# A change to a kernel

A Trainium2 kernel in raw Bass. Each change is traced through the code before it is run; then its result is given, and at the end why.

## The kernel

This version passes the check below. Parts that the changes do not touch are left out, as marked.

~~~python
from contextlib import ExitStack
from collections import namedtuple
import numpy as np
import concourse.bass as bass
from concourse import mybir
ALU = mybir.AluOpType
ACT = mybir.ActivationFunctionType
F32 = mybir.dt.float32
BF16 = mybir.dt.bfloat16
F32R = mybir.dt.float32r
I32 = mybir.dt.int32
U8 = mybir.dt.uint8
AX_X = mybir.AxisListType.X
P = 128
EPS = 1e-5
Step = namedtuple("Step", "half par of")
def before(s, n):
    v = s.par - n
    return Step(s.half + v // s.of, v % s.of, s.of)
def number(s):
    return s.half * s.of + s.par
def need(eng, sem, per, s, k):
    base = per * s.par + k + 1
    if not isinstance(s.half, int):
        eng.wait_ge(sem, s.half * (s.of * per) + base)
    elif s.of * per * s.half + base > 1:
        eng.wait_ge(sem, s.of * per * s.half + base)
def start_at_one(eng, sems):
    for s in sems:
        eng.sem_inc(s, 1)
def build_program(nc, x, wq, wk, wv, wo, wg1, wg2, norm_w, centroids_t, ln_g, ln_b, w1_t, b1, w2_t, b2, out):
    NSEQ, T, D = x.shape
    G1 = wg1.shape[1]
    E = b2.shape[0]
    F = w1_t.shape[1] // (E * (D // P))
    TJ = T // P
    DC = D // P
# ... lines 38 to 40 left out
    N = NSEQ * T
    NT = N // P
    TILES = NT + E - 1
    TS = TILES + 1
    LEVELS = 7
# ... lines 46 to 57 stand in the diff
            return ctx.enter_context(nc.sbuf_tensor(name, shape, dt))
        def sem(name):
            return ctx.enter_context(nc.semaphore(name))
        W2_ALL = E * FC * D
        W2_LATE = W2_ALL // 2
        PHASE1_AB = W2_ALL + 19712
        ARENA = PHASE1_AB + 9232
# ... lines 65 to 67 left out
        class Layout:
            def __init__(self, at, end):
                self.at, self.end = at, end
            def take(self, n):
                self.at += n
                assert self.at <= self.end, (self.at, self.end)
                return arena[:, self.at - n:self.at]
            def take_rounded(self, name, n):
                self.take(n)
                return nc.alloc_sbuf_tensor_at(name, [P, n], F32R, offset=arena_at + 4 * (self.at - n))[:, :]
        w2_sb = arena[:, 0:W2_ALL]
        lay = Layout(0, W2_LATE)
# ... lines 80 to 90 left out
        lay = Layout(W2_ALL, PHASE1_AB)
# ... lines 92 to 105 left out
        lay = Layout(PHASE1_AB, ARENA)
        o_sb = lay.take(TJ * D)
        o_t = lay.take(DC * T)
        x_res = lay.take(TJ * D)
# ... lines 110 to 115 stand in the diff
        w1_now = [lay3.take(DC * F) for _ in range(SLOTS)]
        lay3 = Layout(PHASE1_AB, ARENA)
# ... lines 118 to 148 stand in the diff
        ones = sb("ones", [P, P], F32)
        masks = sb("masks", [P, LEVELS * NCH * HALF], U8)
        y_out = [k_mix[i // 2][:, i % 2 * D:(i % 2 + 1) * D] for i in range(SLOTS)]
# ... lines 152 to 173 stand in the diff
        var_eps = {n: sb(f"{n}_vareps", [P, (2 if n == "u" else 1) * TJ], F32) for n in "xou"}
        rstd = {n: sb(f"{n}_rstd", [P, (2 if n == "u" else 1) * TJ], F32) for n in "xou"}
        shift = {n: sb(f"{n}_shift", [P, (2 if n == "u" else 1) * TJ], F32) for n in "xou"}
        neg_mean = {n: sb(f"{n}_neg_mean", [P, TJ], F32) for n in "xou"}
        base_scale = sb("base_scale", [P, TJ], F32)
        bank_a = [ctx.enter_context(nc.psum_tensor(f"bank_a{i}", [P, 512], F32)) for i in range(2)]
        bank_l = [ctx.enter_context(nc.psum_tensor(f"bank_l{i}", [P, 512], F32)) for i in range(2)]
        bank_b = [ctx.enter_context(nc.psum_tensor(f"bank_b{i}", [P, 512], F32)) for i in range(2)]
        bank_c = [ctx.enter_context(nc.psum_tensor(f"bank_c{i}", [P, 512], F32)) for i in range(2)]
# ... lines 183 to 200 left out
        s_const = sem("constants_ready")
# ... lines 202 to 206 left out
        s_ve = {n: sem(f"{n}_var_eps") for n in "xou"}
        s_rstd = {n: sem(f"{n}_rstd_ready") for n in "xou"}
        s_shift = {n: sem(f"{n}_shift_ready") for n in "xou"}
        s_neg = {n: sem(f"{n}_neg_mean_ready") for n in "xou"}
        s_bscale = sem("base_scale_ready")
# ... lines 212 to 214 left out
        s_tp = sem("xn_transposed")
        s_xnt = sem("xnt_high_ready")
        s_xlo = sem("xnt_low_ready")
        s_kz = sem("kz_done")
# ... lines 219 to 221 left out
        s_qz = sem("qz_done")
        s_qs = sem("q_sigmoid_ready")
        s_q = sem("q_ready")
        s_vg = sem("v_gate_done")
        s_v = sem("v_ready")
        s_gate = sem("gate_ready")
        s_qk = sem("qk_ready")
        s_tree = sem("decay_tree")
        s_q0 = sem("q0_ready")
        s_dz = sem("diag_summed")
        s_at0 = sem("attn_diag_set")
        s_lev = sem("level_scores")
# ... lines 234 to 236 left out
        s_k7 = sem("k_transposed")
        s_kt = sem("k_tok_ready")
        s_kv = sem("kv_done")
        s_state = sem("state_ready")
        s_o = sem("o_done")
        s_og = sem("o_gated")
        s_on = sem("on_ready")
        s_ot = sem("on_transposed")
        s_ont = sem("ont_ready")
        s_y = sem("proj_done")
        s_x1 = sem("x1_ready")
        s_t2 = sem("x1_transposed")
        s_x1t = sem("x1t_ready")
        s_affz = sem("aff_done")
        s_best = sem("best_ready")
        s_aff = sem("aff_ready")
# ... lines 253 to 265 stand in the diff
        s_h = sem("h_done")
        s_hb = sem("h_biased")
        s_hr = sem("h_ready")
# ... lines 269 to 275 stand in the diff
            return buf.rearrange("p (j d) -> p j d", d=w)
        def tree(buf, l):
            n = H * T
            at = 0 if l == 0 else 2 * n - (2 * n >> l)
# ... lines 280 to 286 left out
        PAIR = 4 * P
# ... lines 288 to 292 left out
        def chunk(buf, h, c, which):
            at = (h * TJ // 2 + c // 2) * PAIR + which[c % 2]
# ... lines 295 to 321 left out
        def need_apart(eng, sem, per, s, k):
            need(eng, sem, per, s, k)
            eng.sem_inc(s_held, 1)
        def column(buf, t):
# ... lines 326 to 341 stand in the diff
                a = Step(i // 2, i % 2, 2)
                step(a if i < NSEQ else None, before(a, 1) if 0 < i <= NSEQ else None, before(a, 2) if i > 1 else None,
                     before(a, -1) if i + 1 < NSEQ else None)
            for i in range(NSEQ + 2):
                at(i)
        def rounds(eng, turn):
            for i in range(SLOTS):
                turn(Step(0, i, SLOTS))
            with eng.Fori(1, LAST - 1) as r:
                for i in range(SLOTS):
                    turn(Step(r, i, SLOTS))
            for i in range((LAST - 1) * SLOTS, TILES):
                turn(Step(i // SLOTS, i % SLOTS, SLOTS))
        def exists(t):
            return not isinstance(t.half, int) or number(t) < TILES
        @block.sync
        def _(sp):
# ... lines 359 to 374 left out
            def step(a, b, c, nxt):
# ... lines 376 to 381 left out
                if b is not None:
                    need_apart(sp, s_x1, 2, b, 0)
                    sp.dma_start(tiles(x_res), seq_rows(x_t, b)).then_inc(s_xres, 16)
                if c is not None:
# ... lines 386 to 388 left out
                    sp.dma_start(seq_rows(rows_t, c), tiles(row_sb, RW)).then_inc(s_row_out, 16)
            pipeline(sp, step)
            need(sp, s_y, 2, Step(NSEQ // 2 - 1, 1, 2), 2)
            sp.wait_ge(s_row_out, 16 * NSEQ + 16)
            sp.dma_start(b2_sb, b2.rearrange("e f -> (e f)").partition_broadcast(P)).then_inc(s_b2, 16)
            def turn(t):
                p = t.par
# ... lines 396 to 406 stand in the diff
                made += 1
                ins.then_inc(s_setup, 1)
                pool.wait_ge(s_setup, made)
            own(pool.memset(ident[:, :], 0.0))
            own(pool.affine_select(out=ident[:, :], in_=ident[:, :], compare_op=ALU.not_equal, fill=1.0, base=0,
                                   pattern=[[-1, P]], channel_multiplier=1))
            pool.memset(minus_half[:, :], -0.5)
            own(pool.memset(ones[:, :], 1.0))
# ... lines 415 to 420 stand in the diff
                for side in range(2):
                    pool.wait_ge(s_setup, made + 1 + side * 2 * LEVELS)
                    for l in range(LEVELS):
                        h = 2 ** l
                        for odd in range(2):
                            at = (2 * l + odd) * HALF
                            view = mask_f[:, at:at + HALF].rearrange("p (n h) -> p n h", h=h)
                            sign = -1 if side else 1
                            pool.affine_select(out=view, in_=view, compare_op=ALU.is_ge, fill=0.0,
                                               base=(1 + odd) * h - 1 if side else -odd * h,
                                               pattern=[[-sign * 2 * h, HALF // h], [0, h]],
                                               channel_multiplier=sign).then_inc(s_setup, 1)
                pool.wait_ge(s_setup, made + 1 + 4 * LEVELS)
                pool.sem_inc(s_mask, 1)
            def norm(n, s):
# ... lines 436 to 442 left out
                pool.tensor_tensor(shift[n][:, :], neg_mean[n][:, :], rstd[n][:, :], ALU.mult).then_inc(s_shift[n], 1)
            def double_norm(s):
                need_apart(pool, s_mom["u"], TJ, s, TJ)
                pool.tensor_scalar(neg_mean["u"][:, :], mom["u"][:, :, 0], -1.0, None, ALU.mult).then_inc(s_neg["u"], 1)
                pool.tensor_scalar(var_eps["u"][:, 0:TJ], mom["u"][:, :, 1], EPS, None, ALU.add).then_inc(s_ve["u"], 1)
                pool.tensor_scalar(var_eps["u"][:, TJ:2 * TJ], mom["u"][:, :, 1], 1.0 + EPS, EPS * EPS, ALU.mult,
                                   ALU.add).then_inc(s_ve["u"], 1)
                need(pool, s_ve["u"], 2, s, 2)
                pool.tensor_tensor(rstd["u"][:, :], var_eps["u"][:, :], minus_half[:, :], ALU.pow).then_inc(s_rstd["u"], 1)
                need(pool, s_rstd["u"], 1, s, 1)
                need(pool, s_neg["u"], 1, s, 1)
                pool.tensor_tensor(shift["u"][:, :].rearrange("p (two j) -> p two j", two=2),
# ... lines 455 to 464 stand in the diff
                    need(pool, s_aff, 1, c, 0)
                    double_norm(c)
                if nxt is not None:
# ... lines 468 to 472 left out
                if a is not None:
# ... lines 474 to 477 left out
                    pool.tensor_tensor(queries(kq[a.par]), q_raw.rearrange("p (m s) -> p m s", s=2 * P),
                                       tree(dec, 0).rearrange("p (m s) -> p m s", s=2 * P), ALU.mult).then_inc(s_q0, 1)
                    need(pool, s_k, H, a, H)
                    need(pool, s_dz, H, a, 0)
                    pool.tensor_tensor(split_chunks(qk), split_chunks(q_raw), keys(kq[a.par]), ALU.mult).then_inc(s_qk, 1)
                    need(pool, s_state, 5, before(a, 2), 5)
                    for l in range(1, LEVELS + 1):
                        if l > 1:
                            need(pool, s_tree, LEVELS, a, l - 1)
                        two = tree(dec, l - 1).rearrange("p (n two) -> p n two", two=2)
                        pool.tensor_tensor(tree(dec, l), two[:, :, 0], two[:, :, 1], ALU.mult).then_inc(s_tree, 1)
# ... lines 489 to 529 stand in the diff
        def _(act):
            start_at_one(act, [s_mix, s_xn, s_f, s_on, s_xnt, s_k, s_qs, s_v, s_gate, s_kt, s_ont, s_x1t, s_alpha, s_zn, s_base, s_xl, s_hr])
            act.dma_start(wg1_sb.rearrange("p (c n) -> p c n", c=DC), wg1.rearrange("(c p) n -> p c n", p=P)).then_inc(s_wvg, 16)
# ... lines 533 to 616 left out
                def of(s, f, *args):
                    if s is not None:
                        f(s, *args)
# ... lines 620 to 670 left out
            act.wait_ge(s_w1t, 1)
            copy(wg1_t, bank_b[1][:, 0:DC * P]).then_inc(s_w1tc, 1)
            act.wait_ge(s_w12, 1)
# ... lines 674 to 680 stand in the diff
                need(act, s_h, 2, before(t, 2), 2)
                for i in range(DC):
                    act.activation(xl_t[t.par % 2][:, i * P:(i + 1) * P], bank_b[0][:, i * P:(i + 1) * P], ACT.Identity,
                                   bias=b_col[:, bass.ds(e * DC + i, 1)], scale=g_col[:, bass.ds(e * DC + i, 1)]).then_inc(s_xl, 1)
# ... lines 685 to 690 left out
            def turn(t):
                relu(t)
                if exists(before(t, -2)):
                    gains(before(t, -2))
            act.wait_ge(s_row_out, 16 * NSEQ + 16)
            gains(Step(0, 0, SLOTS))
            gains(Step(0, 1, SLOTS))
# ... lines 698 to 704 stand in the diff
                    need(pe, s_q0, 1, b, 1)
                need(pe, s_mix, 2 * H * LEVELS, b, 2 * (H * l + h + 1))
                need(pe, s_pick, 2 * LEVELS, b, 2 * max(l - 1, 0))
# ... lines 708 to 710 left out
                ins.then_inc(s_lev, 1)
            def transposes(a, i):
# ... lines 713 to 716 left out
                m.then_inc(s_tp, 1)
# ... lines 718 to 781 left out
            def outputs(b, half, between=None):
                need(pe, s_pick, 2 * LEVELS, b, 2 * LEVELS)
                need(pe, s_state, 5, b, 5)
                for c in (2 * half, 2 * half + 1):
                    for h in range(H):
# ... lines 787 to 793 left out
                        if (c % 2, h) == (1, H - 1):
                            m.then_inc(s_o, 1)
                        if between is not None:
                            between(2 * (c * H + h))
                            between(2 * (c * H + h) + 1)
            def o_transposes(c, i):
                if i == 0:
# ... lines 801 to 806 stand in the diff
                m.then_inc(s_ot, 1)
            def out_proj(c, half, j):
                need(pe, s_ont, DC, c, DC)
# ... lines 810 to 813 left out
                if j == 1:
                    m.then_inc(s_y, 1)
            def x1_transposes(c):
                need(pe, s_x1, 2, c, 2)
                for i in range(DC):
                    for j in range(TJ):
                        m = pe.transpose(bank_c[i][:, j * P:(j + 1) * P], tiles(x1)[:, j, i * P:(i + 1) * P], ident[:, :])
                    m.then_inc(s_t2, 1)
            def affinity(c, n):
                j, i = n // DC, n % DC
                if n == 0:
                    need(pe, s_x1t, DC, c, DC)
                m = pe.matmul(bank_c[0][:, j * E:(j + 1) * E], x1_t[:, i * T + j * P:i * T + (j + 1) * P],
# ... lines 827 to 832 stand in the diff
                        f(s, *args)
                if b is not None and isinstance(b.half, int) and number(b) == 0:
                    pe.wait_ge(s_wo, DC)
# ... lines 836 to 876 left out
                if a is None:
                    of(b, outputs, 0)
                    of(b, outputs, 1)
# ... lines 880 to 885 stand in the diff
                    outputs(b, 0, None if c is None else lambda n: affinity(c, n))
# ... lines 887 to 906 stand in the diff
                need(pe, s_xl, DC, t, 0)
                for i in range(DC):
                    m = pe.transpose(bank_b[0][:, i * P:(i + 1) * P], gathered[p][:, i * P:(i + 1) * P], ident[:, :])
                m.then_inc(s_zt, 1)
            def up(t):
                need(pe, s_xl, DC, t, DC)
                pe.wait_ge(s_w1[t.par], t.half * 16 + 16)
                for k in range(FC):
# ... lines 915 to 919 left out
                    if k % 4 == 3:
                        m.then_inc(s_h, 1)
            def down(t):
# ... lines 923 to 925 left out
                for k in range(FC):
                    if k % 4 == 0:
                        need(pe, s_hr, 2, t, k // 4 + 1)
# ... lines 929 to 935 stand in the diff
            pe.wait_ge(s_w2, 16 * E)
            def turn(t):
                if exists(before(t, -1)):
                    up(before(t, -1))
                if exists(before(t, -2)):
                    z_transposes(before(t, -2))
                down(t)
            rounds(pe, turn)
# ... lines 944 to 950 stand in the diff
            def moments(n, s):
                need(dve, s_shift[n], 1, s, 0)
                for j in range(TJ):
# ... lines 954 to 958 left out
            def x_stats(a):
                dve.wait_ge(s_x[a.par], a.half * 16 + 16)
# ... lines 961 to 974 left out
            def pick(b, l):
# ... lines 976 to 979 left out
                for odd in range(2):
# ... lines 981 to 983 left out
                    dve.copy_predicated(picked(attn_t[b.par], l, odd), mask, scores.rearrange("p m (n h) -> p m n h", h=2 ** l)).then_inc(s_pick, 1)
            def attn_diagonal(a, h):
                need(dve, s_o, 2, before(a, 2), 2)
                need(dve, s_dz, H, a, h + 1)
                dve.tensor_tensor(attn_t[a.par][:, h * T:(h + 1) * T].rearrange("p (n t) -> p n t", t=P),
                                  bank_a[h][:, :].rearrange("p (n t) -> p n t", t=P),
                                  ident[:, :].unsqueeze(1).broadcast_to([P, TJ, P]), ALU.mult).then_inc(s_at0, 1)
# ... lines 991 to 1003 stand in the diff
                dve.scalar_tensor_tensor(out=cent, in0=bank_c[0][:, 0:E].unsqueeze(1).broadcast_to([P, DC, E]), scalar=-1.0 / D,
                                         in1=cent, op0=ALU.mult, op1=ALU.add).then_inc(s_cent, 1)
            def decays(a, h):
                need(dve, s_f, H, a, h + 1)
                f = tree(decay[a.par], 0)[:, h * T:(h + 1) * T]
                dve.scalar_tensor_tensor(out=f, in0=f, scalar=0.5, in1=f, op0=ALU.is_equal,
                                         op1=ALU.subtract).then_inc(s_f0, 1)
            def q_mult(a, h):
                need(dve, s_qs, H, a, h + 1)
                dve.tensor_tensor(q_raw[:, h * T:(h + 1) * T], bank_a[h][:, :], q_raw[:, h * T:(h + 1) * T],
                                  ALU.mult).then_inc(s_q, 1)
# ... lines 1015 to 1047 left out
            def step(a, b, c, nxt):
                def of(s, f, *args):
                    if s is not None:
                        f(s, *args)
# ... lines 1052 to 1058 left out
                    if l == 0:
                        of(a, xn_low_part, 1)
                def first_half(b):
                    gating(b, 0)
# ... lines 1063 to 1068 stand in the diff
                    moments("o", c)
                for l in range(1, LEVELS):
                    level(l)
                if b is None and a is not None:
                    dve.wait_ge(s_whigh, 1)
                    dve.tensor_tensor(wk_low, wk_sb, wk_high, ALU.subtract).then_inc(s_wlow, 1)
                    dve.wait_ge(s_whigh, 2)
                    dve.tensor_tensor(wq_low, wq_sb, wq_high, ALU.subtract).then_inc(s_wlow, 1)
# ... lines 1077 to 1083 left out
                if a is None:
                    of(b, states)
                    of(b, first_half)
                    of(b, gating, 1)
                    if b is not None:
                        need(dve, s_og, 2, b, 2)
# ... lines 1090 to 1095 stand in the diff
                of(a, decays, 1)
                of(a, q_mult, 0)
                of(b, states)
                of(a, q_mult, 1)
                if b is not None and c is None:
                    centre()
# ... lines 1102 to 1107 stand in the diff
                    dve.wait_ge(s_mask, 1)
                    dve.tensor_copy(masks[:, :].rearrange("p (l m s) -> p l m s", m=PAIRS, s=HALF),
                                    mask_f.rearrange("p (l s) -> p l s", s=HALF).unsqueeze(2).broadcast_to([P, 2 * LEVELS, PAIRS, HALF])).then_inc(s_mask, 1)
                    dve.wait_ge(s_mask, 2)
            x_stats(Step(0, 0, 2))
            dve.wait_ge(s_vghigh, 1)
            dve.tensor_tensor(vg_half(wvg_low, 0), wv_sb, vg_half(wvg_high, 0), ALU.subtract).then_inc(s_vglow, 1)
            dve.wait_ge(s_vghigh, 2)
            dve.tensor_tensor(vg_half(wvg_low, 1), bank_b[0][:, :].rearrange("p (c n) -> p c n", c=DC),
                              vg_half(wvg_high, 1), ALU.subtract).then_inc(s_vglow, 1)
            dve.wait_ge(s_wo_in, 32)
            for i in range(DC):
                dve.tensor_scalar(wo_sb[:, i * D:(i + 1) * D], wo_sb[:, i * D:(i + 1) * D], norm_col[:, i:i + 1], None,
                                  ALU.mult).then_inc(s_wo, 1)
            pipeline(dve, step)
            done = 0
            def own(ins):
                nonlocal done
# ... lines 1126 to 1197 stand in the diff
                need(dve, s_hr, 2, t, 0)
                need(dve, s_h, 2, t, n + 1)
                b = b1_col[:, bass.ds(e * FC + n * FC // 2, FC // 2)]
                dve.tensor_tensor(h_sb[:, n * 512:(n + 1) * 512].rearrange("p (k t) -> p k t", t=P),
                                  bank_a[n][:, :].rearrange("p (k t) -> p k t", t=P),
                                  b.unsqueeze(2).broadcast_to([P, FC // 2, P]), ALU.add).then_inc(s_hb, 1)
            def finish(t):
# ... lines 1205 to 1208 left out
                dve.tensor_tensor(y_sb, bank_c[p % 2][:, 0:D], b2_sb[:, bass.ds(e * D, D)], ALU.add).then_inc(s_yb, 1)
# ... lines 1210 to 1214 left out
            def turn(t):
                one = before(t, -1) if exists(before(t, -1)) else None
                if one is not None:
                    bias_h(one, 0)
                if not isinstance(t.half, int) or number(t) > 0:
                    finish(before(t, 1))
                if one is not None:
                    bias_h(one, 1)
# ... lines 1223 to 1226 left out
def kernel(**inputs):
# ... lines 1228 to 1236 left out
    E, F, D = g["ffn_w1"].shape
# ... lines 1238 to 1255 left out
~~~

## The check

Each version is built for the chip and then run in the instruction-level simulator with its race detector on. The run must end, and the outputs must be finite and agree with the reference within bounds. A version can fail by a data race, a semaphore race, a deadlock, NaN or inf, wrong values, a read of memory that it has not written, or a refusal by the build. The simulator fills memory that was never written with NaN and refuses most reads of bytes that still belong to an earlier tile. The race detector takes semaphore waits and drains, with what follows from them, as order. Queue order serves between TensorE's matmuls and transposes, except in the row-tile case below; on another engine it does not order a compute instruction's write after an earlier compute instruction's read, whatever the distance. It also counts as data races, when nothing orders them, two engines on one PSUM bank and 32-partition quadrant, reads included; two matmuls from different row tiles of one tiling mode into one bank and quadrant; and two Pool instructions in which different Q7 cores both read or both write the same 16 partitions, the cores being counted from each operand's start partition. A wait on an engine's compute instruction covers its earlier compute instructions. Most reads of SBUF or PSUM bytes last written under another tensor's name are refused, padding included.

## Change 1, to the kernel above

~~~diff
--- before.py
+++ after.py
@@ -46,12 +46,13 @@
     HALF = P // 2
     QSCALE = (2.0 * P) ** -0.5
     RW = 2 * D + 1
-    SKIP = 2 * N
+    REGION = N
     SLOTS = 4
     PAIRS = NCH // 2
     LAST = (TILES - 1) // SLOTS
     assert D == 2 * P and T == 4 * P and G1 == P and NSEQ % 2 == 0 and E == 8
     rows = nc.dram_tensor("routed_rows", (N, RW), F32, kind="Internal").ap()
+    listed = nc.dram_tensor("rows_by_expert", (E * REGION, 1), I32, kind="Internal").ap()
     ctx = ExitStack()
     with ctx:
         def sb(name, shape, dt):
@@ -110,6 +111,7 @@
         x1 = lay.take(TJ * D)
         x1_t = lay.take(DC * T)
         wo_sb = lay.take(DC * D)
+        lay2 = Layout(lay.at, ARENA - (TJ * RW + 4))
         row_sb = Layout(ARENA - (TJ * RW + 4), ARENA).take(TJ * RW + 4)[:, 0:TJ * RW]
         mask_f = x1[:, 0:LEVELS * 2 * HALF]
         lay3 = Layout(W2_ALL, PHASE1_AB)
@@ -118,31 +120,22 @@
         gathered = [lay3.take(RW + 3)[:, 0:RW] for _ in range(SLOTS)]
         h_sb = lay3.take(F)
         h_act = lay3.take(F)
-        lay2 = Layout(PHASE1_AB, ARENA)
-        WIDE = NT * E
-        aff_max = lay2.take(NT)
-        is_max = lay2.take(WIDE)
-        first = lay2.take(NT)
-        onehot = lay2.take(WIDE)
-        count_e = lay2.take(WIDE)
-        cum_e = lay2.take(WIDE)
-        place = is_max
-        slot = lay2.take(NT)
+        earlier = lay2.take(P)
+        is_max = lay2.take(TJ * E)
+        first = lay2.take(TJ)
+        hot = lay2.take(E * (TJ + 1))
+        upto = lay2.take(E * (TJ + 1))
+        carry = lay2.take(E * (TJ + 1))
+        place = lay2.take(TJ * E)
+        slot_f = lay2.take(NT)
         slot_i = lay2.take(NT).bitcast(I32)
-        hi_i = lay2.take(NT).bitcast(I32)
-        lo_i = lay2.take(NT).bitcast(I32)
-        hi_f = lay2.take(NT)
-        lo_f = lay2.take(NT)
-        small = lay2.take(12 * E)
+        ids = lay2.take(NT).bitcast(I32)
+        region_e = lay2.take(E)
+        small = lay2.take(10 * E)
         ntile_i = lay2.take(2 * E).bitcast(I32)
         ge_f = lay2.take(TS * E)
-        texp_f = lay2.take(TS)
-        slot_f = lay2.take(4 * TS)
-        lo_hot = lay2.take(NT * P // 2).bitcast(BF16)
-        hi_hot = lay2.take(NT * 3 * TS // 2).bitcast(BF16)
-        hot = hi_hot.rearrange("p (t k s) -> p t k s", k=3, s=TS)
-        wide = [P, NT, TS]
-        iota_r = lay2.take(P)
+        by_ge = lay2.take(TS * E)
+        per_tile = lay2.take(7 * TS)
         k_mix = [sb(f"k_mix{i}", [P, PAIRS * P], F32)[:, :] for i in range(2)]
         b2_sb = Layout(max(lay2.at, lay3.at), ARENA).take(E * D)
         ident = sb("ident", [P, P], F32)
@@ -152,22 +145,19 @@
         over_masks = masks[:, :].bitcast(F32)
         xl_t = [over_masks[:, i * DC * P:(i + 1) * DC * P] for i in range(2)]
         y_sb = over_masks[:, 2 * DC * P:2 * DC * P + D]
-        not_below = over_masks[:, 2 * DC * P + D:2 * DC * P + D + P]
         norm_col = sb("norm_col", [P, DC], F32)
         cent_sb = sb("cent_sb", [P, DC * E], F32)
         g_col = sb("g_col", [P, E * DC], F32)
         b_col = sb("b_col", [P, E * DC], F32)
         b1_col = sb("b1_col", [P, E * FC], F32)
-        aff = sb("aff", [P, NT * E], F32)
+        aff = sb("aff", [P, TJ * E], F32)
         iota_e = sb("iota_e", [P, E], F32)
         iota_t = sb("iota_t", [P, TS], F32)
         iota_p = sb("iota_p", [P, 1], F32)
         minus_half = sb("minus_half", [P, 2 * TJ], F32)
         tile_expert = sb("tile_expert", [P, TS], I32)
         take_idx = sb("take_idx", [P, TS], I32)
-        put_idx = sb("put_idx", [P, TS], I32)
-        take_now = sb("take_now", [P, SLOTS], I32)
-        put_now = sb("put_now", [P, SLOTS], I32)
+        id_of = sb("id_of", [P, TS], I32)
         aff_best = sb("aff_best", [P, TJ], F32)
         stat = {n: sb(f"{n}_stat", [P, TJ, 6], F32) for n in "xou"}
         mom = {n: sb(f"{n}_mom", [P, TJ, 2], F32) for n in "xou"}
@@ -253,13 +243,15 @@
         s_alpha = sem("alpha_ready")
         s_base = sem("base_ready")
         s_zn = sem("zn_ready")
-        s_r = sem("route_step")
-        s_rank = sem("ranks_done")
-        s_hot = sem("onehots_ready")
-        s_hot_t = sem("onehots_times_tile_ready")
-        s_inv = sem("inverse_done")
+        s_route = sem("row_slots_step")
+        s_rank = sem("rows_ranked")
+        s_slot = sem("row_slots_ready")
+        s_sloti = sem("row_slots_integer")
+        s_total = sem("rows_counted")
+        s_r = sem("tile_table_step")
         s_idx = sem("indices_ready")
-        s_take = sem("take_idx_ready")
+        s_listed = sem("rows_listed")
+        s_ids = [sem(f"ids_gathered{i}") for i in range(SLOTS)]
         s_rows = [sem(f"rows_gathered{i}") for i in range(SLOTS)]
         s_zt = sem("z_transposed")
         s_xl = sem("xl_ready")
@@ -269,7 +261,6 @@
         s_ye = sem("y_done")
         s_yb = sem("y_biased")
         s_yo = sem("y_ready")
-        s_put = sem("put_idx_ready")
         s_out = [sem(f"rows_out{i}") for i in range(SLOTS)]
         s_mask = sem("mask_made")
         def tiles(buf, w=D):
@@ -326,16 +317,14 @@
             if isinstance(t.half, int):
                 return buf[:, number(t):number(t) + 1]
             return buf[:, bass.ds(number(t), 1)]
-        def aff_of(c):
-            if isinstance(c.half, int):
-                return aff[:, number(c) * TJ * E:(number(c) + 1) * TJ * E]
-            return aff[:, bass.ds(number(c) * (TJ * E), TJ * E)]
+        def by_e(ap, n=TJ):
+            return ap.rearrange("p (j e) -> p j e", e=E)
+        hot5 = hot.rearrange("p (e j) -> p e j", e=E)
+        upto5 = upto.rearrange("p (e j) -> p e j", e=E)
         def expert_of(t):
             if isinstance(t.half, int):
                 return tile_expert[0:1, number(t):number(t) + 1]
             return tile_expert[0:1, bass.ds(number(t), 1)]
-        def ones_wide():
-            return ones[:, 0:1].broadcast_to([P, WIDE])
         block = ctx.enter_context(nc.Block())
         def pipeline(eng, step):
             def at(i):
@@ -396,11 +385,11 @@
                 e = sp.value_load(expert_of(t), min_val=0, max_val=E - 1)
                 need(sp, s_h, 2, before(t, SLOTS), 2)
                 sp.dma_start(w1_now[p], w1_t[:, bass.ds(e * (DC * F), DC * F)]).then_inc(s_w1[p], 16)
-            sp.wait_ge(s_idx, 3)
+            sp.wait_ge(s_idx, 2)
             rounds(sp, turn)
         @block.gpsimd
         def _(pool):
-            start_at_one(pool, [*s_ve.values(), *s_neg.values(), *s_rstd.values(), *s_shift.values(), s_tree, s_qk, s_q0, s_bscale, s_take, s_put])
+            start_at_one(pool, [*s_ve.values(), *s_neg.values(), *s_rstd.values(), *s_shift.values(), s_sloti, s_tree, s_qk, s_q0, s_bscale])
             made = 0
             def own(ins):
                 nonlocal made
@@ -415,6 +404,15 @@
             pool.iota(iota_e[:, :], pattern=[[1, E]], base=0, channel_multiplier=0, allow_small_or_imprecise_dtypes=True)
             pool.iota(iota_t[:, :], pattern=[[1, TS]], base=0, channel_multiplier=0, allow_small_or_imprecise_dtypes=True)
             own(pool.iota(iota_p[:, :], pattern=[[0, 1]], base=0, channel_multiplier=1, allow_small_or_imprecise_dtypes=True))
+            pool.iota(ids, pattern=[[P, NT]], base=0, channel_multiplier=1)
+            pool.iota(region_e, pattern=[[REGION, E]], base=0, channel_multiplier=0, allow_small_or_imprecise_dtypes=True)
+            pool.memset(earlier, 1.0)
+            pool.memset(carry, 1.0)
+            own(pool.memset(upto, 0.0))
+            own(pool.affine_select(out=earlier, in_=earlier, compare_op=ALU.is_gt, fill=0.0, base=0,
+                                   pattern=[[1, P]], channel_multiplier=-1))
+            own(pool.memset(carry.rearrange("p (e j) -> p e j", e=E)[:, :, 0], 0.0))
+            own(pool.tensor_copy(upto5[0:1, :, TJ], region_e[0:1, :]))
             pool.sem_inc(s_const, 1)
             def make_masks():
                 pool.memset(mask_f, 1.0).then_inc(s_setup, 1)
@@ -455,10 +453,21 @@
                                    neg_mean["u"][:, :].unsqueeze(1).broadcast_to([P, 2, TJ]),
                                    rstd["u"][:, :].rearrange("p (two j) -> p two j", two=2), ALU.mult).then_inc(s_shift["u"], 1)
                 pool.tensor_scalar(base_scale[:, :], rstd["u"][:, 0:TJ], 1.0, None, ALU.add).then_inc(s_bscale, 1)
+            def list_rows(c):
+                n = number(c)
+                need(pool, s_slot, 2, c, 2)
+                pool.tensor_copy(slot_i[:, n * TJ:(n + 1) * TJ], slot_f[:, n * TJ:(n + 1) * TJ]).then_inc(s_sloti, 1)
+                need_apart(pool, s_sloti, 1, c, 1)
+                for j in range(TJ):
+                    t = n * TJ + j
+                    pool.indirect_dma_start(out=listed, out_offset=bass.IndirectOffsetOnAxis(ap=slot_i[:, t:t + 1], axis=0),
+                                            in_=ids[:, t:t + 1], in_offset=None).then_inc(s_listed, 16)
             def step(a, b, c, nxt):
                 if c is not None and b is not None:
                     need(pool, s_on, TJ, c, 0)
                     norm("o", c)
+                if c is not None and number(c) > 0:
+                    list_rows(before(c, 1))
                 if c is not None:
                     need(pool, s_zn, TJ, c, 0)
                     need(pool, s_base, TJ, c, 0)
@@ -489,41 +498,35 @@
             norm("x", Step(0, 0, 2))
             make_masks()
             pipeline(pool, step)
-            pool.wait_ge(s_aff, NSEQ + 1)
-            made += 1 + 4 * LEVELS
-            own(pool.iota(iota_r, pattern=[[1, P]], base=0, channel_multiplier=0, allow_small_or_imprecise_dtypes=True))
-            own(pool.memset(not_below, 0.0))
-            own(pool.affine_select(out=not_below, in_=not_below, compare_op=ALU.is_gt, fill=-1.0, base=0,
-                                   pattern=[[1, P]], channel_multiplier=-1))
-            pool.sem_inc(s_const, 1)
-            pool.wait_ge(s_hot, 1)
-            pool.tensor_tensor(hot[:, :, 2, :], hot[:, :, 0, :], iota_t[:, 0:NT].unsqueeze(2).broadcast_to(wide),
-                               ALU.mult).then_inc(s_hot_t, 1)
+            list_rows(Step(NSEQ // 2 - 1, 1, 2))
+            pool.wait_ge(s_listed, 16 * NT)
             pool.wait_ge(s_row_out, 16 * NSEQ + 16)
-            pool.wait_ge(s_idx, 3)
-            def gather(t):
-                p = t.par
-                need(pool, s_yo, 1, before(t, SLOTS), 1)
-                pool.tensor_copy(take_now[:, p:p + 1], column(take_idx, t)).then_inc(s_take, 1)
-                need_apart(pool, s_take, 1, t, 1)
+            pool.wait_ge(s_idx, 2)
+            def fetch_ids(n):
+                pool.indirect_dma_start(out=id_of[:, n:n + 1], out_offset=None, in_=listed,
+                                        in_offset=bass.IndirectOffsetOnAxis(ap=take_idx[:, n:n + 1], axis=0)).then_inc(s_ids[n % SLOTS], 16)
+            def gather(n):
+                p = n % SLOTS
+                pool.wait_ge(s_ids[p], 16 * (n // SLOTS) + 16)
+                need(pool, s_yo, 1, Step(n // SLOTS - 1, p, SLOTS), 1)
                 pool.indirect_dma_start(out=gathered[p], out_offset=None, in_=rows,
-                                        in_offset=bass.IndirectOffsetOnAxis(ap=take_now[:, p:p + 1], axis=0)).then_inc(s_rows[p], 16)
-            def scatter(t):
-                p = t.par
-                if not isinstance(t.half, int) or t.half > 0:
-                    pool.wait_ge(s_out[p], t.half * 16)
-                pool.tensor_copy(put_now[:, p:p + 1], column(put_idx, t)).then_inc(s_put, 1)
-                need_apart(pool, s_put, 1, t, 1)
-                need_apart(pool, s_yo, 1, t, 1)
-                pool.indirect_dma_start(out=out, out_offset=bass.IndirectOffsetOnAxis(ap=put_now[:, p:p + 1], axis=0),
+                                        in_offset=bass.IndirectOffsetOnAxis(ap=id_of[:, n:n + 1], axis=0)).then_inc(s_rows[p], 16)
+            def scatter(n):
+                p = n % SLOTS
+                need(pool, s_yo, 1, Step(n // SLOTS, p, SLOTS), 1)
+                pool.indirect_dma_start(out=out, out_offset=bass.IndirectOffsetOnAxis(ap=id_of[:, n:n + 1], axis=0),
                                         in_=y_out[p], in_offset=None, bounds_check=N - 1, oob_is_err=False).then_inc(s_out[p], 16)
-            for p in range(SLOTS):
-                gather(Step(0, p, SLOTS))
-            def turn(t):
-                if exists(before(t, -SLOTS)):
-                    gather(before(t, -SLOTS))
-                scatter(t)
-            rounds(pool, turn)
+            for n in range(SLOTS):
+                fetch_ids(n)
+            for n in range(SLOTS):
+                gather(n)
+                fetch_ids(n + SLOTS)
+            for n in range(TILES):
+                if n + SLOTS < TILES:
+                    gather(n + SLOTS)
+                if n + 2 * SLOTS < TILES:
+                    fetch_ids(n + 2 * SLOTS)
+                scatter(n)
             for p in range(SLOTS):
                 pool.wait_ge(s_out[p], 16 * ((TILES - p + SLOTS - 1) // SLOTS))
         @block.scalar
@@ -674,7 +677,7 @@
             copy(vg_half(wvg_high, 1), bank_b[0][:, :].rearrange("p (c n) -> p c n", c=DC)).then_inc(s_vghigh, 1)
             pipeline(act, step)
             act.wait_ge(s_small, 64)
-            act.wait_ge(s_idx, 3)
+            act.wait_ge(s_idx, 2)
             def gains(t):
                 e = act.value_load(expert_of(t), min_val=0, max_val=E - 1)
                 need(act, s_zt, 1, t, 1)
@@ -698,7 +701,7 @@
             rounds(act, turn)
         @block.tensor
         def _(pe):
-            start_at_one(pe, [s_tp, s_kz, s_qz, s_vg, s_dz, s_lev, s_k7, s_kv, s_o, s_ot, s_y, s_t2, s_affz, s_zt, s_h, s_ye])
+            start_at_one(pe, [s_tp, s_kz, s_qz, s_vg, s_dz, s_lev, s_k7, s_kv, s_o, s_ot, s_y, s_t2, s_affz, s_rank, s_zt, s_h, s_ye])
             def level(b, l, h):
                 buf = kq[b.par]
                 if l == 0:
@@ -801,6 +804,7 @@
                     need(pe, s_aff, 1, c, 0)
                 else:
                     need(pe, s_x1t, DC, c, 0)
+                    need(pe, s_slot, 2, c, 0)
                 for j in range(TJ):
                     need(pe, s_on, TJ, c, TJ if i else j + 1)
                     m = pe.transpose(bank_c[i][:, j * P:(j + 1) * P], tiles(o_sb)[:, j, i * P:(i + 1) * P], ident[:, :])
@@ -827,6 +831,11 @@
                               cent_sb[:, i * E:(i + 1) * E], start=(i == 0), stop=(i == DC - 1))
                 if n == DC * TJ - 1:
                     m.then_inc(s_affz, 1)
+            def ranks(c):
+                need(pe, s_route, 6, c, 6)
+                need(pe, s_x1t, DC, c, DC)
+                pe.matmul(bank_c[1][:, 0:E * TJ], earlier, hot5[:, :, 1:TJ + 1], start=True, stop=False)
+                pe.matmul(bank_c[1][:, 0:E * TJ], ones[:, :], upto5[:, :, 0:TJ], start=False, stop=True).then_inc(s_rank, 1)
             def step(a, b, c, nxt):
                 def of(s, f, *args):
                     if s is not None:
@@ -880,6 +889,7 @@
                     of(c, x1_transposes)
                     for n in range(DC * TJ):
                         of(c, affinity, n)
+                    of(c, ranks)
                     return
                 of(c, x1_transposes)
                 if b is not None:
@@ -887,20 +897,11 @@
                 of(b, outputs, 1)
                 of(a, diagonal, 0)
                 of(a, diagonal, 1)
+                of(c, ranks)
             pe.wait_ge(s_const, 1)
             gate_weights()
             pipeline(pe, step)
-            pe.wait_ge(s_r, 5)
-            pe.wait_ge(s_const, 2)
-            pe.matmul(bank_a[0][:, 0:WIDE], not_below, onehot, start=True, stop=True)
-            pe.matmul(bank_a[1][:, 0:WIDE], ones[:, :], onehot, start=True, stop=True).then_inc(s_rank, 1)
-            for g in range(4):
-                pe.wait_ge(s_hot, g + 3)
-                pe.wait_ge(s_hot_t, 1)
-                for t in range(g * NT // 4, (g + 1) * NT // 4):
-                    m = pe.matmul(bank_b[1][:, 0:3 * TS], lo_hot[:, t * P:(t + 1) * P], hi_hot[:, t * 3 * TS:(t + 1) * 3 * TS],
-                                  start=(t == 0), stop=(t == NT - 1))
-            m.then_inc(s_inv, 1)
+            pe.matmul(bank_a[0][:, 0:E], ones[:, :], upto5[:, :, TJ], start=True, stop=True).then_inc(s_total, 1)
             def z_transposes(t):
                 p = t.par
                 pe.wait_ge(s_rows[p], t.half * 16 + 16)
@@ -929,7 +930,7 @@
                     m = pe.matmul(bank_c[p][:, 0:D], h_act[:, k * P:(k + 1) * P], w2_sb[:, bass.ds(e * (FC * D) + k * D, D)],
                                   start=(k == 0), stop=(k == FC - 1))
                 m.then_inc(s_ye, 1)
-            pe.wait_ge(s_idx, 3)
+            pe.wait_ge(s_idx, 2)
             z_transposes(Step(0, 0, SLOTS))
             z_transposes(Step(0, 1, SLOTS))
             up(Step(0, 0, SLOTS))
@@ -944,7 +945,7 @@
         @block.vector
         def _(dve):
             start_at_one(dve, [*s_stat.values(), *s_mom.values(), s_xlo, s_f0, s_q, s_up, s_pick, s_state, s_og,
-                               s_x1, s_at0, s_aff, s_best, s_hb, s_yb, s_yo])
+                               s_x1, s_at0, s_aff, s_best, s_route, s_slot, s_hb, s_yb, s_yo])
             def sums(n, src, js):
                 for j in js:
                     dve.bn_stats(stat[n][:, j, :], tiles(src)[:, j]).then_inc(s_stat[n], 1)
@@ -991,13 +992,38 @@
             def affinities(c):
                 need(dve, s_rstd["u"], 1, c, 1)
                 need(dve, s_affz, 1, c, 1)
-                dve.tensor_tensor(aff_of(c).rearrange("p (j e) -> p j e", e=E),
-                                  bank_c[0][:, 0:TJ * E].rearrange("p (j e) -> p j e", e=E),
+                dve.tensor_tensor(by_e(aff[:, :]), by_e(bank_c[0][:, 0:TJ * E]),
                                   rstd["u"][:, 0:TJ].unsqueeze(2).broadcast_to([P, TJ, E]), ALU.mult).then_inc(s_aff, 1)
                 need(dve, s_aff, 1, c, 1)
                 need(dve, s_alpha, 1, c, 0)
-                dve.tensor_reduce(aff_best[:, :], aff_of(c).rearrange("p (j e) -> p j e", e=E), AX_X,
-                                  ALU.max).then_inc(s_best, 1)
+                dve.tensor_reduce(aff_best[:, :], by_e(aff[:, :]), AX_X, ALU.max).then_inc(s_best, 1)
+            def route(c):
+                def over_e(ap):
+                    return ap.unsqueeze(2).broadcast_to([P, TJ, E])
+                def over_j(ap):
+                    return ap.unsqueeze(1).broadcast_to([P, TJ, E])
+                need(dve, s_best, 1, c, 1)
+                dve.tensor_tensor(by_e(is_max), by_e(aff[:, :]), over_e(aff_best[:, :]), ALU.is_equal).then_inc(s_route, 1)
+                need(dve, s_route, 6, c, 1)
+                dve.scalar_tensor_tensor(out=by_e(is_max), in0=by_e(is_max), scalar=-float(E), in1=over_j(iota_e[:, :]),
+                                         op0=ALU.mult, op1=ALU.add).then_inc(s_route, 1)
+                need(dve, s_route, 6, c, 2)
+                dve.tensor_reduce(first, by_e(is_max), AX_X, ALU.min).then_inc(s_route, 1)
+                need(dve, s_rank, 1, c, 0)
+                need(dve, s_slot, 2, c, 0)
+                dve.tensor_copy(hot5[:, :, 0], upto5[:, :, TJ]).then_inc(s_route, 1)
+                need(dve, s_route, 6, c, 3)
+                dve.scalar_tensor_tensor(out=hot5[:, :, 1:TJ + 1].rearrange("p e j -> p j e"), in0=over_j(iota_e[:, :]),
+                                         scalar=-float(E), in1=over_e(first), op0=ALU.add, op1=ALU.is_equal).then_inc(s_route, 1)
+                need(dve, s_route, 6, c, 5)
+                dve.tensor_tensor_scan(out=upto, data0=carry, data1=hot, initial=0.0, op0=ALU.mult, op1=ALU.add).then_inc(s_route, 1)
+            def slots(c):
+                n = number(c)
+                need(dve, s_rank, 1, c, 1)
+                dve.tensor_tensor(by_e(place), bank_c[1][:, 0:E * TJ].rearrange("p (e j) -> p j e", e=E),
+                                  hot5[:, :, 1:TJ + 1].rearrange("p e j -> p j e"), ALU.mult).then_inc(s_slot, 1)
+                need(dve, s_slot, 2, c, 1)
+                dve.tensor_reduce(slot_f[:, n * TJ:(n + 1) * TJ], by_e(place), AX_X, ALU.add).then_inc(s_slot, 1)
             def centre():
                 dve.wait_ge(s_csum, 1)
                 cent = cent_sb[:, :].rearrange("p (c e) -> p c e", e=E)
@@ -1063,6 +1089,8 @@
                     need(dve, s_og, 2, b, 1)
                     sums("o", o_sb, (0, 1))
                 level(0)
+                if c is not None and number(c) > 0:
+                    slots(before(c, 1))
                 if c is not None and b is not None:
                     need(dve, s_og, 2, c, 2)
                     sums("o", o_sb, (2, 3))
@@ -1090,6 +1118,7 @@
                         sums("o", o_sb, (2, 3))
                         moments("o", b)
                     of(c, affinities)
+                    of(c, route)
                     return
                 of(nxt, x_stats)
                 of(a, decays, 0)
@@ -1102,6 +1131,7 @@
                 of(b, first_half)
                 of(c, affinities)
                 of(b, gating, 1)
+                of(c, route)
                 of(a, attn_diagonal, 0)
                 of(a, attn_diagonal, 1)
                 if b is None:
@@ -1126,72 +1156,41 @@
                 done += 1
                 ins.then_inc(s_r, 1)
                 dve.wait_ge(s_r, done)
-            def te(ap):
-                return ap.rearrange("p (t e) -> p t e", e=E)
-            def over_t(ap):
-                return ap.unsqueeze(1).broadcast_to([P, NT, E])
-            def over_e(ap):
-                return ap.unsqueeze(2).broadcast_to([P, NT, E])
-            dve.wait_ge(s_aff, NSEQ + 1)
-            dve.wait_ge(s_zn, TJ * NSEQ + 1)
-            dve.wait_ge(s_base, TJ * NSEQ + 1)
-            own(dve.tensor_reduce(aff_max, te(aff[:, :]), AX_X, ALU.max))
-            own(dve.tensor_tensor(te(is_max), te(aff[:, :]), over_e(aff_max), ALU.is_equal))
-            own(dve.scalar_tensor_tensor(out=te(is_max), in0=te(is_max), scalar=-float(E), in1=over_t(iota_e[:, :]),
-                                         op0=ALU.mult, op1=ALU.add))
-            own(dve.tensor_reduce(first, te(is_max), AX_X, ALU.min))
-            own(dve.scalar_tensor_tensor(out=te(onehot), in0=over_t(iota_e[:, :]), scalar=-float(E), in1=over_e(first),
-                                         op0=ALU.add, op1=ALU.is_equal))
-            own(dve.memset(small[:, 0:1], 0.0))
-            dve.wait_ge(s_rank, 1)
-            own(dve.tensor_copy(count_e.rearrange("p (e t) -> p t e", e=E), te(bank_a[1][:, 0:WIDE])))
-            own(dve.tensor_tensor_scan(out=cum_e, data0=ones_wide(), data1=count_e, initial=0.0, op0=ALU.mult, op1=ALU.add))
-            prior = small[:, 0:E]
-            upto = small[:, 1:E + 1]
-            n_e = small[:, 2 * E:3 * E]
-            nt_e = small[:, 4 * E:5 * E]
-            t_upto = small[:, 5 * E:6 * E]
-            off = small[:, 6 * E:7 * E]
-            own(dve.tensor_copy(upto, cum_e.rearrange("p (e t) -> p e t", e=E)[:, :, NT - 1]))
-            own(dve.tensor_tensor(n_e, upto, prior, ALU.subtract))
+            def over_tiles(ap):
+                return ap.unsqueeze(1).broadcast_to([P, TS, E - 1])
+            def table(ap):
+                return ap[:, 0:TS * (E - 1)].rearrange("p (s e) -> p s e", e=E - 1)
+            slots(Step(NSEQ // 2 - 1, 1, 2))
+            end_e, n_e, nt_e, t_upto, at_e, last_e, d_at, d_last, row_at = (small[:, i * E:(i + 1) * E] for i in range(9))
+            number_1, picked_e, sum_at, sum_last, row, last_row = (per_tile[:, i * TS:(i + 1) * TS] for i in range(6))
+            dve.wait_ge(s_total, 1)
+            own(dve.tensor_copy(end_e, bank_a[0][:, 0:E]))
+            own(dve.tensor_tensor(n_e, end_e, region_e, ALU.subtract))
             own(dve.tensor_scalar(ntile_i[:, 0:E], n_e, float(P - 1), None, ALU.add))
             own(dve.tensor_scalar(ntile_i[:, E:2 * E], ntile_i[:, 0:E], 7, None, ALU.arith_shift_right))
             own(dve.tensor_copy(nt_e, ntile_i[:, E:2 * E]))
             own(dve.tensor_tensor_scan(out=t_upto, data0=ones[:, 0:E], data1=nt_e, initial=0.0, op0=ALU.mult, op1=ALU.add))
-            own(dve.tensor_tensor(off, t_upto, nt_e, ALU.subtract))
-            own(dve.scalar_tensor_tensor(out=off, in0=off, scalar=float(P), in1=prior, op0=ALU.mult, op1=ALU.subtract))
-            own(dve.tensor_tensor(te(place), te(bank_a[0][:, 0:WIDE]), cum_e.rearrange("p (e t) -> p t e", e=E), ALU.add))
-            own(dve.tensor_tensor(te(place), te(place), over_t(off), ALU.add))
-            own(dve.tensor_tensor(place, place, onehot, ALU.mult))
-            own(dve.tensor_reduce(slot, te(place), AX_X, ALU.add))
-            own(dve.tensor_copy(slot_i, slot))
-            own(dve.tensor_scalar(hi_i, slot_i, 7, None, ALU.arith_shift_right))
-            own(dve.tensor_scalar(lo_i, slot_i, P - 1, None, ALU.bitwise_and))
-            own(dve.tensor_copy(hi_f, hi_i))
-            own(dve.tensor_copy(lo_f, lo_i))
-            dve.tensor_tensor(hot[:, :, 0, :], iota_t[:, :].unsqueeze(1).broadcast_to(wide), hi_f.unsqueeze(2).broadcast_to(wide),
-                              ALU.is_equal).then_inc(s_hot, 1)
-            dve.wait_ge(s_hot, 1)
-            dve.tensor_scalar(hot[:, :, 1, :], hot[:, :, 0, :], iota_p[:, 0:1], None, ALU.mult).then_inc(s_hot, 1)
-            dve.wait_ge(s_const, 2)
-            lo3 = lo_hot.rearrange("p (t r) -> p t r", r=P)
-            for g in range(4):
-                n = NT // 4
-                dve.tensor_tensor(lo3[:, g * n:(g + 1) * n], iota_r.unsqueeze(1).broadcast_to([P, n, P]),
-                                  lo_f[:, g * n:(g + 1) * n].unsqueeze(2).broadcast_to([P, n, P]), ALU.is_equal).then_inc(s_hot, 1)
-            own(dve.tensor_tensor(ge_f[:, 0:TS * (E - 1)].rearrange("p (s e) -> p s e", e=E - 1),
-                                  iota_t[:, :].unsqueeze(2).broadcast_to([P, TS, E - 1]),
-                                  t_upto[:, 0:E - 1].unsqueeze(1).broadcast_to([P, TS, E - 1]), ALU.is_ge))
-            own(dve.tensor_reduce(texp_f, ge_f[:, 0:TS * (E - 1)].rearrange("p (s e) -> p s e", e=E - 1), AX_X, ALU.add))
-            dve.tensor_copy(tile_expert[:, :], texp_f).then_inc(s_idx, 1)
-            dve.wait_ge(s_inv, 1)
-            own(dve.tensor_copy(slot_f[:, 0:3 * TS], bank_b[1][:, 0:3 * TS]))
-            own(dve.scalar_tensor_tensor(out=slot_f[:, 3 * TS:4 * TS], in0=slot_f[:, 2 * TS:3 * TS], scalar=float(P),
-                                         in1=slot_f[:, TS:2 * TS], op0=ALU.mult, op1=ALU.add))
-            own(dve.tensor_scalar(slot_f[:, 0:TS], slot_f[:, 0:TS], -float(SKIP), float(SKIP), ALU.mult, ALU.add))
-            dve.tensor_copy(take_idx[:, :], slot_f[:, 3 * TS:4 * TS]).then_inc(s_idx, 1)
-            dve.tensor_tensor(put_idx[:, :], slot_f[:, 0:TS], slot_f[:, 3 * TS:4 * TS], ALU.add).then_inc(s_idx, 1)
-            dve.wait_ge(s_idx, 3)
+            own(dve.tensor_scalar(number_1, iota_t[:, :], 1.0, t_upto[:, E - 1:E], ALU.add, ALU.min))
+            own(dve.tensor_tensor(table(ge_f), number_1.unsqueeze(2).broadcast_to([P, TS, E - 1]), over_tiles(t_upto[:, 0:E - 1]),
+                                  ALU.is_gt))
+            own(dve.tensor_reduce(picked_e, table(ge_f), AX_X, ALU.add))
+            dve.tensor_copy(tile_expert[:, :], picked_e).then_inc(s_idx, 1)
+            own(dve.tensor_tensor(at_e, nt_e, t_upto, ALU.subtract))
+            own(dve.scalar_tensor_tensor(out=at_e, in0=at_e, scalar=float(P), in1=region_e, op0=ALU.mult, op1=ALU.add))
+            own(dve.tensor_tensor(d_at[:, 0:E - 1], at_e[:, 1:E], at_e[:, 0:E - 1], ALU.subtract))
+            own(dve.tensor_tensor(d_last[:, 0:E - 1], end_e[:, 1:E], end_e[:, 0:E - 1], ALU.subtract))
+            own(dve.tensor_scalar(last_e[:, 0:1], end_e[:, 0:1], -1.0, None, ALU.add))
+            own(dve.tensor_scalar(row_at[:, 0:1], at_e[:, 0:1], -float(P), None, ALU.add))
+            own(dve.tensor_tensor(row_at[:, 1:2], row_at[:, 0:1], iota_p[:, 0:1], ALU.add))
+            own(dve.tensor_tensor(table(by_ge), table(ge_f), over_tiles(d_at[:, 0:E - 1]), ALU.mult))
+            own(dve.tensor_reduce(sum_at, table(by_ge), AX_X, ALU.add))
+            own(dve.tensor_tensor(table(by_ge), table(ge_f), over_tiles(d_last[:, 0:E - 1]), ALU.mult))
+            own(dve.tensor_reduce(sum_last, table(by_ge), AX_X, ALU.add))
+            own(dve.scalar_tensor_tensor(out=row, in0=number_1, scalar=float(P), in1=sum_at, op0=ALU.mult, op1=ALU.add))
+            own(dve.tensor_scalar(row, row, row_at[:, 1:2], None, ALU.add))
+            own(dve.tensor_scalar(last_row, sum_last, last_e[:, 0:1], None, ALU.add))
+            dve.tensor_tensor(take_idx[:, :], row, last_row, ALU.min).then_inc(s_idx, 1)
+            dve.wait_ge(s_idx, 2)
             dve.wait_ge(s_b2, 16)
             def bias_h(t, n):
                 e = dve.value_load(expert_of(t), min_val=0, max_val=E - 1)
~~~

### Trace

1. Hunks in order.
- Constants: `SKIP` gives way to `REGION = N`; new DRAM `listed`, (E*N, 1) I32.
- Arena: `lay2` moves from `PHASE1_AB` to `lay.at`, ending below `row_sb`; new or redefined `earlier`, `hot`, `upto`, `carry`, `place`, `slot_f`, `ids`, `region_e`, `by_ge`, `per_tile`.
- `sb`: `aff` shrinks to TJ*E; `id_of` replaces `put_idx`, `take_now`, `put_now`; `not_below` goes.
- Semaphores: `s_route`, `s_rank`, `s_slot`, `s_sloti`, `s_total`, `s_listed`, `s_ids[4]`; `s_put`, `s_take`, `s_hot*`, `s_inv` go; `s_idx` target 3 becomes 2.
- Pool: setup constants, `list_rows`, unrolled gather/scatter.
- PE: `ranks` into `bank_c[1]`, totals into `bank_a[0]`, a new wait in `o_transposes`.
- DVE: `route`, `slots`, a new tile table.

2. Space. D=256, TJ=4, DC=2, T=512. `lay` takes 4*1024 + 1024 + 512 = 5632 floats; `row_sb` takes 2056 of 9232, so `lay2` has 1544. It takes 420 + 3*NT + 23*TS = 604 + 26*NT, which fits for NT up to 36 (1436 at NT=32, if NSEQ is 8). NSEQ is not printed. At NT=32 `b2_sb` runs from 7068 to 9116, inside 9232; it overlaps `row_sb`, but its load follows `sp.wait_ge(s_row_out, 16 * NSEQ + 16)`. `gathered`, `h_sb` and `h_act` use 0 to 4112, below `lay2`.

3. Setup bytes. `own(pool.memset(upto, 0.0))` waits `s_setup`, covering the unowned memsets and iotas before it on Pool. `affine_select` keeps i - p > 0, so `earlier[k,m]` is 1 for k < m. `carry` is zero at j=0 of each expert; `upto5[0:1, :, TJ]` holds `region_e` on partition 0 only. Does DVE's first `route` follow this? `affinities` waits `s_rstd["u"]`, raised by a later Pool instruction after those waits, so yes.

4. `route`, values. `first` is argmax - E; `hot5[:, :, 1:]` is the one-hot. The scan restarts at j=0 from the carried value, so `upto[e,j]` is base plus this partition's hits in tiles 0 to j-1. `ones` times `upto5[:, :, 0:TJ]` gives region plus earlier tiles' counts; `earlier` times `hot5[:, :, 1:]` adds lower partitions. The first matmul has `start=True`, the second `start=False`, over the same 32 columns; that accumulates. The moving operand is a three-dimensional view onto a flat 32-column output; the element counts match.

5. `route`, hazards. Sequence 1: the copy into `hot5[:, :, 0]` waits `s_rank` for sequence 0 (value 2, after start 1) and `s_slot` value 3, so PE and `slots(0)` have finished reading `hot`. Reading the old `upto` is ordered because `ranks(0)` waited six `s_route` increments. The scan waits five, covering the copy that read `upto`. For sequence 0, `need(..., 0)` evaluates to 1 and emits no wait, correctly. `aff` is overwritten only after the earlier `s_route` wait of 1.

6. `bank_c[1]`. `ranks(c)` waits `s_x1t` for DC, so both transposed banks are evacuated. DVE reads in `slots` after `s_rank`. The next PE writer is `o_transposes(c, 1)`, which carries `need(pe, s_slot, 2, c, 0)`. For sequence 1 that is 3, reached when `slots(0)` ends. The bank has an order in both directions.

7. Could that wait deadlock? In DVE's step `slots(before(c, 1))` precedes the last `sums("o")` and `moments("o", c)`, on which `o_transposes` already depends. `slots` needs `ranks` from the end of PE's previous step, which needs `route`; `route` precedes `attn_diagonal` in DVE and needs nothing later from PE. Pool's `list_rows` stands after `norm("o", c)`, itself later than `slots`. At i = NSEQ+1 `slots(NSEQ-2)` runs in the step and `slots(NSEQ-1)` after the pipeline. No cycle.

8. `bank_a[0]` totals. The old wait `s_r >= 5` is gone. PE's preceding `ranks` of the last sequence waited DVE's final `s_route` and ACT's last `s_x1t`, and these cover earlier readers on both engines. `up` writes the bank only after `s_idx >= 2`, past DVE's copy into `end_e`.

9. Table arithmetic. `at_e` is region minus 128 times earlier tiles. Row = (number_1 - 1)*128 + p + at of the chosen expert, clamped to `end_e - 1`. A surplus tile has `number_1` clamped to the total, so it repeats the last real tile. Every index names a written entry of `listed`; unwritten parts are not fetched. Integers up to 8*N stay exact in fp32. Each dependent DVE operation goes through `own`'s wait.

10. Listing and fetching. `slot_i` has its own columns; the copy is waited by `s_sloti` before the DMAs. Readers wait `s_listed` for 16*NT, the full total, so no partial count is trusted. `s_ids[p]`: `fetch_ids(4)` follows the wait of `gather(0)` at 16; `gather(4)` waits 32, then `fetch_ids(8)`. In the last trips the `TILES` guards stop both. `id_of` columns are distinct and its scatter use follows the gather's wait.

11. Gather and scatter. `gather(4)` waits `s_yo` value 2, tile 0 done; `scatter(0)` also waits 2. Pool's `s_out[p]` wait went with `put_now`, which it protected; the wait guarding `y_out` reuse on DVE would be in omitted lines.

12. Repeated destinations. Surplus tiles scatter the same `out` rows as the last real tile, and clamped lanes repeat a row within one DMA. Scatters n and n+1 use different slots and nothing orders their completion; the Trainium skill says DMAs through one queue are not ordered. Values: identical id, row and expert give identical results, and the skill says a repeated row in a plain copy keeps one writer's data, so the data is right whichever lands. Would the race detector flag it? The old scatters of different slots were also unordered on `out`, so it does not treat each as writing all of `out`; whether it resolves actual indirect rows cannot be settled from the printed lines. This remains the open exposure.

13. Removed DVE waits on `s_zn` and `s_base` guarded the old `lay2` over phase data. The new `lay2` overlaps none; ACT, Pool and SP still wait `s_row_out` before the reused regions.

14. Forecast. Ranks, table and semaphores close. The riskiest new access is the PE write and DVE read of `bank_c[1]`, closed by `need(pe, s_slot, 2, c, 0)`; the remaining doubt is a data race on repeated `out` rows. A pass is expected, with that doubt priced in.

Verdict before the run: it passes the check (chance of passing: 64 in 100).

### Result

The version failed with a data race.

~~~text
RaceCondition: Single-core race (core 0)
WRITE(out) without proper synchronization with prior op WRITE(out) that updates rows_out3 to 144, but this WRITE only waited on rows_out3 >= 128. Both are SDMA packets (numbered per (queue, engine) ring, over the whole run, in the order their producers registered them): prior is packet #145 on SWDGE queue 0 (qPoolDynamic) engine 0; current is packet #146 on SWDGE queue 0 (qPoolDynamic) engine 0: same ring (engine 0), but no packet from #145 up to (not including) #146 carries DMB or WB, and a bit on the later packet itself orders nothing before it. Remedy: DMB or WB on the earlier packet (or on [cut]
Prior Instruction I-1535 :  PL DMACopy out=[dt.float32@out_set:[[256, 4096], [1, 256]]] in=[dt.float32@k_mix1_set+256:[[512, 128], [1, 256]], dt.int32@id_of_set+35:[[40, 128], [1, 1]], R[Pool_val_4095_1533]] queue=qPoolDynamic mode=Copy oob_is_err=False cce_op=AluOpType.bypass single_packet=False ant_dge_precooked=False  update:S[rows_out3]+=16
Current Instruction I-1539 :  PL DMACopy out=[dt.float32@out_set:[[256, 4096], [1, 256]]] in=[dt.float32@k_mix0_set:[[512, 128], [1, 256]], dt.int32@id_of_set+36:[[40, 128], [1, 1]], R[Pool_val_4095_1537]] queue=qPoolDynamic mode=Copy oob_is_err=False cce_op=AluOpType.bypass single_packet=False ant_dge_precooked=False  update:S[rows_out0]+=16
~~~

## Trying a fix

Step 12 named this exposure: `id_of` column 36 is a surplus tile whose scatter repeats rows of column 35 in `out`, needing `rows_out3` at 144 with only 128 waited. Every scatter from tile NT onward must await its predecessor's full count, which also chains consecutive surplus tiles.

~~~diff
--- before.py
+++ after.py
@@ -515,4 +515,6 @@
                 p = n % SLOTS
                 need(pool, s_yo, 1, Step(n // SLOTS, p, SLOTS), 1)
+                if n >= NT:
+                    pool.wait_ge(s_out[(n - 1) % SLOTS], 16 * ((n - 1) // SLOTS) + 16)
                 pool.indirect_dma_start(out=out, out_offset=bass.IndirectOffsetOnAxis(ap=id_of[:, n:n + 1], axis=0),
                                         in_=y_out[p], in_offset=None, bounds_check=N - 1, oob_is_err=False).then_inc(s_out[p], 16)
~~~

At least NT tiles are real, so every surplus scatter has a number of NT or more. Scatter 36 now waits for 144 on `s_out[3]`, and 37 and 38 continue the chain. Each awaited DMA is already issued, so no cycle arises. Earlier scatters passed unflagged, which suggests that rows are resolved and repeats inside one DMA are accepted. Remaining doubt lies in the final tiles and in the output comparison, neither of which this run reached. Chance of passing: 86 in 100.

The patched version passed the check.

The run confirms that full-count waits between the last scatters satisfy the check (not run on a chip). It does not show where surplus tiles begin. "must await its predecessor's full count" is too strong: real tiles from NT on name distinct rows and need no such wait. The patch therefore over-orders: it adds a wait before each of the seven scatters 32 to 38, real tiles included. Another place to mend is the scatter's index, sent past `bounds_check=N - 1` for surplus tiles, for instance in a column apart from the one that the gather reads.

## Why change 1 failed

Two DMAs that write the same bytes need something that orders them, such as a wait on the first one's full completion count; the Trainium skill's DMA page says that a shared queue or engine does not order them. Before the change, `put_idx` added `SKIP` to empty places, so `bounds_check=N - 1` dropped them. By the code both tiles compute the same rows with the same expert, so either order should leave the same bytes on a chip.

The trace in hindsight. Steps 9 and 12 held the cause: "repeats the last real tile" and "nothing orders their completion". Step 12 then answered it with "the data is right whichever lands", and step 14 still forecast a pass. Equal values do not exempt two unordered writes under the stated check.

The clue was in step 12 itself. The older scatters from different slots passed unordered because their real rows were disjoint: `SKIP` sent empty places out of bounds. That pointed to a detector that goes by actual rows, and the removal of `SKIP` made rows coincide. Any run with fewer than 39 real tiles has such a pair.

Step 12 also stretched the skill's repeated-row statement: it concerns one DMA, not two. The patched version still repeats rows inside one DMA, for the clamped lanes of a partly filled tile, and it passed. The space sums of step 2 recount correctly, at 1436 floats for NT=32.

To carry over. When a change lets two indirect scatters name the same rows, for instance by replacing out-of-bounds padding with clamped, repeated indices, list those DMAs and find what orders them, such as a full-count semaphore wait between them; identical data does not excuse unordered writes in this check.
